# A change to a kernel

A Trainium2 kernel in raw Bass. Each change is traced through the code before it is run; then its result is given, and at the end why.

## The inputs

From the reference program:

~~~python
kernel_name = 'mk_gnn_preln_d4_gnn_r64_4ec2b2'
~~~

The reference program's inputs, by name, type and shape:

~~~text
x: float32 [100000, 32]
src: int32 [25000]
dst: int32 [25000]
edge_attr_16: float32 [25000, 16]
edge_attr_3: float32 [25000, 3]
L0_gnn_mu: float32 [32, 3]
L0_gnn_sigma: float32 [32, 3]
L0_gnn_W: float32 [32, 32]
L0_gnn_b: float32 [32]
L1_gnn_W1: float32 [64, 32, 32]
L1_gnn_R1: float32 [32, 32]
L1_gnn_b1: float32 [32]
L1_gnn_g1: float32 [32]
L1_gnn_be1: float32 [32]
L1_gnn_W2: float32 [64, 32, 32]
L1_gnn_R2: float32 [32, 32]
L1_gnn_b2: float32 [32]
L1_gnn_g2: float32 [32]
L1_gnn_be2: float32 [32]
L1_gnn_W3: float32 [64, 32, 32]
L1_gnn_R3: float32 [32, 32]
L1_gnn_b3: float32 [32]
L1_gnn_g3: float32 [32]
L1_gnn_be3: float32 [32]
L3_gnn_w1a: float32 [48, 96]
L3_gnn_b1a: float32 [96]
L3_gnn_w1b: float32 [96, 96]
L3_gnn_b1b: float32 [96]
L3_gnn_w2a: float32 [128, 48]
L3_gnn_b2a: float32 [48]
L3_gnn_w2b: float32 [48, 32]
L3_gnn_b2b: float32 [32]
~~~

## The kernel

This version passes the check below. Parts that the changes do not touch are left out, as marked.

~~~python
from contextlib import ExitStack
import concourse.bass as bass
from concourse import mybir
F32, BF16, I32 = mybir.dt.float32, mybir.dt.bfloat16, mybir.dt.int32
ACT, ALU, AX = mybir.ActivationFunctionType, mybir.AluOpType, mybir.AxisListType
N, F, E = 100000, 32, 25000
P, Q = 128, 4
BLOCKS = 50
EC = BLOCKS * P
EP = Q * EC
ROWS = EP // P
HR = ROWS // 2
FULL = E // P
REST = E - FULL * P
NB = N // Q // BLOCKS
NP = NB // 4
TW = F + 2
PADROW = N + Q * P
TN = N + Q * P + 32
SLOTS = TN * TW // 2
KS, K3 = 4, 64
# ... lines 22 to 27 stand in the diff
BDS = ["W0", "R1", "R2", "R3"] + [f"w1x{j}" for j in range(3)] + [f"w1e{j}" for j in range(3)] \
    + [f"wcA{j}" for j in range(3)] + [f"wcB{j}" for j in range(3)] + ["w2aA", "w2aB", "w2bA", "w2bB"]
VECS = ["b0", "b1", "b2", "b3", "g1", "g2", "g3", "be1", "be2", "be3", "mu0", "mu1", "mu2", "sg0", "sg1", "sg2",
        "b2aA", "b2aB", "b2b", "bcA", "bcB", "eps", "a0", "c0", "a1", "c1", "a2", "c2", "a3", "c3"]
CONSTS = ["ident", "centre", "mean", "groups", "shift"]
def after(e, sem, n):
    if not isinstance(n, int) or n > 0:
        e.wait_ge(sem, n)
def each_block(e, step):
    for j in (1, 2):
        step(2 * j - 2, 0, j)
        step(2 * j - 1, 1, j)
    with e.Fori(3, BLOCKS // 2 + 1) as j:
        step(2 * j - 2, 0, j)
        step(2 * j - 1, 1, j)
def each_block_ahead(e, head, body):
    head(0, 0, 1)
    for j in (1, 2):
        head(2 * j - 1, 1, j)
        body(2 * j - 2, 0, j)
        head(2 * j, 0, j + 1)
        body(2 * j - 1, 1, j)
    with e.Fori(3, BLOCKS // 2) as j:
        head(2 * j - 1, 1, j)
        body(2 * j - 2, 0, j)
# ... lines 53 to 57 left out
def staged(e, *stages):
# ... lines 59 to 61 left out
        for lag, step in stages:
# ... lines 63 to 75 left out
def ln_centre(pe, s, n, t, i, g):
    after(pe, s["x" + n], i + 1)
    after(pe, s["h" + n], i)
    pe.matmul(t["cen"], g["centre"], t["x"], start=True, stop=True).then_inc(s["cen" + n], 1)
def ln_square(act, s, n, t, i):
    after(act, s["cen" + n], i + 1)
    act.activation(t["sq"], t["cen"], ACT.Square).then_inc(s["sq" + n], 1)
def ln_mean(pe, s, n, t, i, g):
    after(pe, s["sq" + n], i + 1)
    pe.matmul(t["var"], g["mean"], t["sq"], start=True, stop=True).then_inc(s["var" + n], 1)
def ln_root(act, s, n, t, i, g):
    after(act, s["var" + n], i + 1)
    act.activation(t["sd"], t["var"], ACT.Sqrt, bias=g["V"]["eps"]).then_inc(s["sd" + n], 1)
def bc(ap, n):
    return ap.unsqueeze(len(ap.shape)).broadcast_to(list(ap.shape) + [n])
# ... lines 91 to 96 left out
def sems(c, nc, phase, names):
    names = names.split()
    kept = {n: nc.alloc_semaphore(f"{phase}_{n}") for n in names if n[:3] == "got" or n[:4] == "sent"}
    s = {n: c.enter_context(nc.semaphore(f"{phase}_{n}")) for n in names if n not in kept}
    def zero():
        with nc.Block() as block:
            @block.gpsimd
            def _(e):
                for sem in s.values():
                    e.sem_clear(sem)
    c.callback(zero)
    return s | kept
def at(t, i, n=P):
    return t[:, bass.ds(i * n, n)]
def tiles(t, i):
    return t[:, :].rearrange("p (q b) -> p q b", q=Q)[:, :, bass.ds(i, 1)].rearrange("p q b -> p (q b)")
def copy(e, out, in_):
    return e.tensor_scalar(out, in_, 0.0, None, ALU.add)
LN = "x cen sq var sd rs h"
def ln_sems(n):
    return " ".join(a + n for a in LN.split())
def ln_tensor(pe, s, n, t, i, g):
    after(pe, s["x" + n], i + 1)
    after(pe, s["h" + n], i)
    pe.matmul(t["cen"], g["centre"], t["x"], start=True, stop=True).then_inc(s["cen" + n], 1)
    after(pe, s["sq" + n], i + 1)
    pe.matmul(t["var"], g["mean"], t["sq"], start=True, stop=True).then_inc(s["var" + n], 1)
def ln_scalar(act, s, n, t, i, g):
    after(act, s["cen" + n], i + 1)
    act.activation(t["sq"], t["cen"], ACT.Square).then_inc(s["sq" + n], 1)
    after(act, s["var" + n], i + 1)
    act.activation(t["sd"], t["var"], ACT.Sqrt, bias=g["V"]["eps"]).then_inc(s["sd" + n], 1)
# ... lines 129 to 133 left out
def stage_indices(e, s, st, k, j, table, i):
    e.tensor_copy(st[:, k, :], tiles(table, i)).then_inc(s[f"stg{k}"], 1)
    e.wait_ge(s[f"stg{k}"], 1)
    after(e, s[f"stg{k}"], j)
def gather(e, s, st, k, j, i, table, src, dst, used):
    after(e, used, i - 1)
    stage_indices(e, s, st, k, j, table, i)
    for q in range(Q):
        e.indirect_dma_start(dst[:, k, q, :], None, src, bass.IndirectOffsetOnAxis(ap=st[:, k, q:q + 1], axis=0)).then_inc(s[f"got{k}"], 16)
GATHER = "stg0 stg1 got0 got1"
def scan_phase(nc, g, tag, arrays):
    same, first, carry = g["same"], g["first"], g["carry"]
    n = len(arrays)
    with ExitStack() as c:
        s = sems(c, nc, tag, "scan x c copied")
# ... lines 149 to 170 left out
def setup(nc, g):
    a, V, BD, sb, psum = g["a"], g["V"], g["BD"], g["sb"], g["psum"]
    same, last, first, MSG, ident = g["same"], g["last"], g["first"], g["MSG"], g["ident"]
    srcflat, sameflat, lastflat = g["srcflat"], g["sameflat"], g["lastflat"]
    HS, HDW = g["HS"], g["HDW"][:, :, :, :].rearrange("p b w c -> p (b w c)")
    with ExitStack() as c:
        s = sems(c, nc, "in", "const clear zero idx idxw wts vec tails attr wide table pads xin0 xin1 xcp xout0 xout1 rowsf "
# ... lines 178 to 192 left out
        pt = psum(c, "pt", [P, 2, P])
# ... lines 194 to 389 left out
def degrees(nc, g):
    a, sb, psum, MSG, ident = g["a"], g["sb"], g["psum"], g["MSG"], g["ident"]
    scan_phase(nc, g, "cnt", [MSG])
    with ExitStack() as c:
        s = sems(c, nc, "deg", "fix eidx flat rows tr cnt pairs sd rd stg0 stg1 sent0 sent1")
        cr = sb(c, "cr", [HR, 2, P])
        pt = psum(c, "pt", [P, 2, P])
# ... lines 397 to 436 left out
            def step(i, k, j):
                after(e, s[f"sent{k}"], 64 * (j - 1))
                e.tensor_copy(pv[:, k], pairs[:, bass.ds(i, 1)].rearrange("p b q w -> p (b q) w")).then_inc(s[f"stg{k}"], 1)
                e.tensor_copy(st[:, k, :], tiles(g["slotI"], i)).then_inc(s[f"stg{k}"], 1)
                e.wait_ge(s[f"stg{k}"], 1)
                after(e, s[f"stg{k}"], 2 * j)
                for q in range(Q):
                    e.indirect_dma_start(slots, bass.IndirectOffsetOnAxis(ap=st[:, k, q:q + 1], axis=0), pv[:, k, q, :], None,
                                         bounds_check=SLOTS - 1, oob_is_err=False).then_inc(s[f"sent{k}"], 16)
# ... lines 446 to 448 left out
def layer0(nc, g):
    a, V, BD, sb, psum, ident = g["a"], g["V"], g["BD"], g["sb"], g["psum"], g["ident"]
    with ExitStack() as c:
        s = sems(c, nc, "l0", "const " + GATHER + " stf0 stf1 sts0 sts1 sent row0 row1 att0 att1 " + ln_sems("e")
                 + " xt gau g2 g3 ex m mw mwc sc eq cb ld ld2 ld3 addi sum av pad zi")
        xd = psum(c, "xd", [P, P])
# ... lines 455 to 457 left out
        gx, st, ss = sb(c, "gx", [P, 2, Q, F]), sb(c, "st", [P, 2, Q], I32), sb(c, "ss", [P, 2, Q], I32)
        x, sq, sd, h, m = (sb(c, n, [P, P]) for n in ("x", "sq", "sd", "h", "m"))
        att, gq, gs = sb(c, "att", [P, 2, P, 3]), sb(c, "gq", [P, 3, P]), sb(c, "gs", [P, P])
        row, S = sb(c, "row", [P, 2, Q * P]), sb(c, "S", [P, Q, Q * P])
        junk, sc, cb, ld = sb(c, "junk", [P, Q * P]), sb(c, "sc", [P, Q]), sb(c, "cb", [P, Q]), sb(c, "ld", [P, Q])
        mw, av, ai = sb(c, "mw", [P, Q, F]), sb(c, "av", [P, 2, Q, TW]), sb(c, "ai", [P, 2, Q], I32)
# ... lines 464 to 513 left out
        def _(e):
            def head(i, k, j):
                after(e, s[f"got{k}"], 64 * j)
                after(e, s["xe"], i)
                e.transpose(xd[:, :], gx[:, k, :, :], ident).then_inc(s["xt"], 1)
                ln_tensor(e, s, "e", t, i, g)
            def body(i, k, j):
# ... lines 521 to 531 left out
        def _(e):
            def head(i, k, j):
# ... lines 534 to 544 left out
            def body(i, k, j):
                after(e, s["mw"], i + 1)
                after(e, s["sum"], i)
                e.copy(mw[:, :, :], pw[:, :].rearrange("p (q f) -> p q f", q=Q)).then_inc(s["mwc"], 1)
                after(e, s["sum"], i + 1)
                after(e, s["sent"], 64 * (i - 1))
                e.wait_ge(s["pad"], 1)
                e.copy(av[:, k, :, 0:F], pe_[:, :, :]).then_inc(s["av"], 1)
            each_block_ahead(e, head, body)
        @block.vector
        def _(e):
            e.memset(av[:, :, :, :], 0.0).then_inc(s["pad"], 1)
            e.wait_ge(s["const"], 32)
            def head(i, k, j):
# ... lines 559 to 568 left out
            def body(i, k, j):
# ... lines 570 to 590 left out
def place(nc, g):
    V, sb, psum, ident, HS, HDW = g["V"], g["sb"], g["psum"], g["ident"], g["HS"], g["HDW"]
    with ExitStack() as c:
        s = sems(c, nc, "pl", GATHER + " stgd0 stgd1 tb0 tb1 xs0 xs1 xo0 xo1 yo0 yo1 et zt tc gc ptr hc " + ln_sems("e") + " " + ln_sems("z"))
        pxe, pxz = psum(c, "pxe", [P, 2, P]), psum(c, "pxz", [P, NB])
        cene, vare = psum(c, "cene", [P, 2 * P]), psum(c, "vare", [P, 2 * P])
        cenz, varz = psum(c, "cenz", [P, NB]), psum(c, "varz", [P, NB])
        gx, st = sb(c, "gx", [P, 2, 2, Q, TW]), sb(c, "st", [P, 2, 2, Q], I32)
        gc = sb(c, "gc", [P, 2, Q, F])
        tb, tc = sb(c, "tb", [NP, 2, Q, 4, TW]), sb(c, "tc", [NP, 4, Q, F])
        xe, sqe, sde, he = sb(c, "xe", [P, 2, 2 * P]), sb(c, "sqe", [P, 2 * P]), sb(c, "sde", [P, 2 * P]), sb(c, "he", [P, 2 * P])
        xz, sqz, sdz, hz = sb(c, "xz", [P, 2, NB]), sb(c, "sqz", [P, NB]), sb(c, "sdz", [P, NB]), sb(c, "hz", [P, 2, NB])
        tab = g["table"][0:N, :].rearrange("(q b p n) w -> b p q (n w)", q=Q, b=BLOCKS, p=NP)
        def te(k):
            return {"x": xe[:, k], "cen": cene[:, :], "sq": sqe[:, :], "var": vare[:, :], "sd": sde[:, :], "rs": sde[:, :], "h": he[:, :]}
# ... lines 606 to 670 left out
        def _(e):
            def step(i, k, j):
# ... lines 673 to 679 left out
                copy(e, tiles(g["cntS"], i), gx[:, k, 0, :, F + 1]).then_inc(s["ptr"], 1)
# ... lines 681 to 684 left out
                copy(e, HDW[:, bass.ds(i, 1)].rearrange("p b w c -> p (b w) c"), bc_first(he[:, P:2 * P], 2)).then_inc(s["hc"], 1)
            each_block(e, step)
    with ExitStack() as c:
        s = sems(c, nc, "ds", "m z sd r")
# ... lines 689 to 698 left out
            e.tensor_tensor(g["dinvS"][:, :], z[:, 0], z[:, 1], ALU.mult)
# ... lines 700 to 703 left out
def spline(nc, g, l):
    a, V, BD, sb, psum, ident = g["a"], g["V"], g["BD"], g["sb"], g["psum"], g["ident"]
    HS, MSG, basis = g["HS"], g["MSG"], g["basis"]
    with ExitStack() as c:
        s = sems(c, nc, f"sp{l}", "w " + GATHER + " yi0 yi1 yo0 yo1 ex ev lk ey hs hsd t1 t4 cf tt ttc y prod red m mw "
                 "zh zr zv zl zy st ag")
        px, pt = psum(c, "px", [P, P]), psum(c, "ptm", [P, P])
        ptt = psum(c, "ptt", [P, Q, P])
        py = [psum(c, f"py{n}", [P, 512]) for n in range(2)]
        pm, pz = psum(c, "pm", [P, P]), psum(c, "pz", [P, NB])
        Wl = sb(c, "Wl", [P, 16, F])
        gx, st = sb(c, "gx", [P, 2, Q, F]), sb(c, "st", [P, 2, Q], I32)
        v, lk, hs = sb(c, "v", [P, P]), sb(c, "lk", [P, P]), sb(c, "hs", [P, P])
# ... lines 717 to 726 left out
        def _(e):
# ... lines 728 to 730 left out
            def load(i, k, j):
                after(e, s["zy"], i - 1)
                e.dma_start(yz[:, k], g["yf"][bass.ds(i + (l - 1) * BLOCKS, 1)].rearrange("b p c -> (b p) c")).then_inc(s[f"yi{k}"], 16)
            def store(i, k, j):
                after(e, s["zy"], i + 1)
                e.dma_start(g["yf"][bass.ds(i + l * BLOCKS, 1)].rearrange("b p c -> (b p) c"), zv[:, k]).then_inc(s[f"yo{k}"], 16)
# ... lines 737 to 740 left out
        def _(e):
            e.wait_ge(s["w"], 64)
            def head(i, k, j):
                if l > 1:
# ... lines 745 to 747 left out
                    e.matmul(px[:, :], gx[:, k, :, :], ident, start=False, stop=True).then_inc(s["ex"], 1)
# ... lines 749 to 753 left out
                e.transpose(pt[:, :], hs[:, :], ident).then_inc(s["t1"], 1)
# ... lines 755 to 758 left out
            def body(i, k, j):
                after(e, s["ttc"], i + 1)
                for q in range(Q):
                    after(e, s["prod"], Q * i + q - 1)
                    e.matmul(py[q % 2][:, :], TT[:, k, q, :], Wl[:, :, :], start=True, stop=True).then_inc(s["y"], 1)
                after(e, s["red"], Q * (i + 1))
                after(e, s["mw"], i)
                e.transpose(pm[:, :], msg[:, :, :], ident).then_inc(s["m"], 1)
            each_block_ahead(e, head, body)
        @block.scalar
        def _(e):
            def head(i, k, j):
                after(e, s[f"yi{k}"], 16 * j)
                e.activation(yz[:, k], yz[:, k], ACT.Identity, bias=C, scale=A).then_inc(s["zh"], 1)
                if l > 1:
                    after(e, s["ex"], i + 1)
                    after(e, s["ey"], i)
                    e.activation(v[:, :], px[:, :], ACT.Identity, bias=V[f"b{l - 1}"]).then_inc(s["ev"], 1)
# ... lines 777 to 780 left out
                if l > 1:
# ... lines 782 to 784 left out
                    e.activation(hs[:, :], lk[:, :], ACT.Identity, bias=C, scale=A).then_inc(s["hs"], 1)
                after(e, s["tt"], i + 1)
                after(e, s["y"], Q * (i - 1))
                e.copy(TT[:, k], ptt[:, :, :]).then_inc(s["ttc"], 1)
            each_block(e, head)
        @block.vector
        def _(e):
            def head(i, k, j):
                if l > 1:
# ... lines 794 to 797 left out
                    e.tensor_tensor(lk[:, :], lk[:, :], at(HS, i), ALU.add).then_inc(s["ey"], 1)
                else:
                    after(e, s["t1"], i)
                    copy(e, hs[:, :], at(HS, i)).then_inc(s["hs"], 1)
                b0, b1, b2 = (basis[:, d].rearrange("p (q b) k -> p q b k", q=Q)[:, :, bass.ds(i, 1)].rearrange("p q b k -> p (q b) k") for d in range(3))
                after(e, s["prod"], Q * (i - 1))
                e.tensor_tensor(cf[:, k], bc(b1, KS), bc_mid(b0, KS), ALU.mult).then_inc(s["cf"], 1)
                if l > 1:
                    after(e, s["hs"], i + 1)
                    copy(e, at(HS, i), hs[:, :]).then_inc(s["hsd"], 1)
                after(e, s["t1"], i + 1)
                after(e, s["tt"], i)
                e.tensor_tensor(T4[:, :, :, :], bc_mid(pt[:, :].rearrange("p (q f) -> p q f", q=Q), KS), bc(b2, F), ALU.mult).then_inc(s["t4"], 1)
# ... lines 811 to 816 left out
                e.bn_stats(g["stats"][:, bass.ds(i, 1), :].rearrange("p b c -> p (b c)"), zv[:, k]).then_inc(s["st"], 1)
            def body(i, k, j):
                after(e, s["cf"], i + 1)
                after(e, s["m"], i)
                for q in range(Q):
# ... lines 822 to 824 left out
                    e.tensor_tensor(prod[:, q % 2], py[q % 2][:, :].rearrange("p (k f) -> p k f", f=F),
                                    bc(cf[:, k, q].rearrange("p a b -> p (a b)"), F), ALU.mult).then_inc(s["prod"], 1)
# ... lines 827 to 829 left out
                copy(e, at(MSG, i), pm[:, :]).then_inc(s["mw"], 1)
            each_block_ahead(e, head, body)
            e.wait_ge(s["st"], BLOCKS)
            e.bn_aggr(g["agg"][:, 0:2], g["stats"][:, :, :].rearrange("p b (t c) -> p (b t) c", c=3)).then_inc(s["ag"], 1)
def run_end(nc, g, l):
    V, BD, sb, psum, ident = g["V"], g["BD"], g["sb"], g["psum"], g["ident"]
# ... lines 836 to 842 stand in the diff
        f = sb(c, "f", [P, 8])
        block = c.enter_context(nc.Block())
        def hdw(i):
            return HDW[:, bass.ds(i, 1)].rearrange("p b w c -> p (b w) c")
        @block.sync
        def _(e):
            def store(i, k, j):
                after(e, s["ag"], i + 1)
                e.dma_start(g["runs"][0:EP, :].rearrange("(q b p) f -> b p q f", q=Q, b=BLOCKS)[bass.ds(i, 1)].rearrange("b p q f -> (b p) q f"),
                            ag[:, k]).then_inc(s[f"r{k}"], 16)
            each_block(e, store)
            for k in range(2):
                e.wait_ge(s[f"r{k}"], 16 * (BLOCKS // 2))
        @block.tensor
        def _(e):
# ... lines 858 to 864 stand in the diff
                e.matmul(px[:, :, :], BD[f"R{l}"], hdw(i), start=True, stop=False, skip_group_check=True)
                e.matmul(px[:, 0, :], ag[:, k, :, :], ident, start=False, stop=True, skip_group_check=True).then_inc(s["x"], 1)
            staged(e, (0, rows), (1, states))
            e.wait_ge(s["f"], 1)
            e.matmul(pg[:, :], g["groups"], f[:, 0:2], start=True, stop=True).then_inc(s["p"], 1)
        @block.scalar
        def _(e):
            def body(i, k, j):
                after(e, s["x"], i + 1)
                after(e, s["y"], i - 1)
                e.activation(v[:, k], px[:, :, :], ACT.Identity, bias=V[f"b{l}"]).then_inc(s["v"], 1)
            each_block(e, body)
# ... lines 877 to 879 left out
        def _(e):
            def carried(i, k, j):
                after(e, s["t"], i - 1)
                e.scalar_tensor_tensor(mt[:, k, :], at(g["first"], i), g["carry"][:, 0:1], at(MSG, i), ALU.mult, ALU.add).then_inc(s["mt"], 1)
            def means(i, k, j):
# ... lines 885 to 891 stand in the diff
                    e.scalar_tensor_tensor(v[:, k], v[:, k], SLOPE, v[:, k], ALU.mult, ALU.max).then_inc(s["lk"], 1)
            def states(i, k, j):
                if l < 3:
                    after(e, s["lk"], i + 1)
                e.tensor_tensor(hdw(i), v[:, k], hdw(i), ALU.add).then_inc(s["y"], 1)
            def ends(i, k, j):
                after(e, s["y"], i + 1)
                after(e, s["st"], 2 * i)
                e.tensor_tensor(ym[:, :, :], hdw(i), bc_first(at(g["last"], i), 2), ALU.mult).then_inc(s["ym"], 1)
            def statistics(i, k, j):
                after(e, s["ym"], i + 1)
                for w in range(2):
                    e.bn_stats(stats[:, w, bass.ds(i, 1), :].rearrange("p b c -> p (b c)"), ym[:, w, :]).then_inc(s["st"], 1)
            staged(e, (3, leaky), (1, means), (3, states), (0, carried), (3, ends), (3, statistics))
            e.wait_ge(s["st"], 2 * BLOCKS)
            for w in range(2):
                e.bn_aggr(sums[:, w, :], stats[:, w].rearrange("p b (t c) -> p (b t) c", c=3)).then_inc(s["n"], 1)
            e.wait_ge(s["n"], 2)
            for w, (mean, var) in enumerate(((sums[:, 0, 0:1], sums[:, 0, 1:2]), (sums[:, 1, 0:1], sums[:, 1, 1:2]))):
                e.scalar_tensor_tensor(var, mean, mean, var, ALU.mult, ALU.add).then_inc(s["n"], 1)
            e.wait_ge(s["n"], 4)
            e.tensor_tensor(f[:, 2:4], sums[:, 0, :], sums[:, 1, :], ALU.subtract).then_inc(s["n"], 1)
# ... lines 914 to 920 left out
            e.tensor_scalar(f[:, 4:6], pg[:, :], 1.0 / N, None, ALU.mult).then_inc(s["q"], 1)
# ... lines 922 to 936 left out
            flat = HDW[:, :, :, :].rearrange("p b w c -> p (b w c)")
            e.tensor_scalar(flat, flat, V[f"a{l}"], V[f"c{l}"], ALU.mult, ALU.add).then_inc(s["norm"], 1)
def xsd_block(g, i):
    return g["xsd"][bass.ds(i, 1)].rearrange("b p c -> (b p) c")
# ... lines 941 to 947 stand in the diff
        v, hn, hm = sb(c, "v", [P, P]), sb(c, "hn", [P, P]), sb(c, "hm", [P, Q, F])
        x, sq, sd, h = sb(c, "x", [P, 2, 2 * P]), sb(c, "sq", [P, 2 * P]), sb(c, "sd", [P, 2 * P]), sb(c, "h", [P, 2 * P])
        xi = sb(c, "xi", [P, 2, 2 * P])
        def te(k):
            return {"x": x[:, k], "cen": cen[:, :], "sq": sq[:, :], "var": var[:, :], "sd": sd[:, :], "rs": sd[:, :], "h": h[:, :]}
        block = c.enter_context(nc.Block())
        @block.gpsimd
        def _(e):
            each_block(e, lambda i, k, j: gather(e, s, st, k, j, i, g["ptrI"], g["runs"], gx, s["ex"]))
# ... lines 957 to 1025 stand in the diff
        def _(e):
            def store(i, k, j):
                after(e, s["ag"], i + 1)
                e.dma_start(g["runs"][0:EP, :].rearrange("(q b p) f -> b p q f", q=Q, b=BLOCKS)[bass.ds(i, 1)].rearrange("b p q f -> (b p) q f"),
                            ag[:, k]).then_inc(s[f"r{k}"], 16)
            each_block(e, store)
            for k in range(2):
# ... lines 1033 to 1063 stand in the diff
        s = sems(c, nc, f"hg{n}", GATHER + " t hs hm m mw")
        pt, pm = psum(c, "pt", [P, P]), psum(c, "pm", [P, P])
        gx, st, hm = sb(c, "gx", [P, 2, Q, F]), sb(c, "st", [P, 2, Q], I32), sb(c, "hm", [P, Q, F])
        block = c.enter_context(nc.Block())
        @block.gpsimd
        def _(e):
            def step(i, k, j):
                after(e, s["hm"], i - 1)
                gather(e, s, st, k, j, i, g["ptrI"], g["runs"], gx, s["t"])
            each_block(e, step)
        @block.tensor
        def _(e):
            def step(i, k, j):
                after(e, s[f"got{k}"], 64 * j)
                after(e, s["hs"], i)
                e.transpose(pt[:, :], gx[:, k, :, :], ident).then_inc(s["t"], 1)
                after(e, s["hm"], i + 1)
                after(e, s["mw"], i)
                e.transpose(pm[:, :], hm[:, :, :], ident).then_inc(s["m"], 1)
            each_block(e, step)
        @block.vector
        def _(e):
            def step(i, k, j):
                after(e, s[f"got{k}"], 64 * j)
                after(e, s["m"], i)
                e.tensor_tensor(hm[:, :, :], gx[:, k], bc(tiles(g["dinvS"], i), F), ALU.mult).then_inc(s["hm"], 1)
                after(e, s["t"], i + 1)
                e.tensor_tensor(at(HS, i), pt[:, :], at(HS, i), ALU.add).then_inc(s["hs"], 1)
                after(e, s["m"], i + 1)
                copy(e, at(MSG, i), pm[:, :]).then_inc(s["mw"], 1)
            each_block(e, step)
def dense_end(nc, g):
    V, BD, sb, psum, ident = g["V"], g["BD"], g["sb"], g["psum"], g["ident"]
    with ExitStack() as c:
        s = sems(c, nc, "de", "yi0 yi1 xi0 xi1 oo0 oo1 y3 ab ga gb o ov o2 ot oc " + ln_sems("1") + " " + ln_sems("2"))
        cen1, var1, cen2, var2 = (psum(c, n, [P, NB]) for n in ("cen1", "var1", "cen2", "var2"))
        pa, pb, po = psum(c, "pa", [P, NB]), psum(c, "pb", [P, NB]), psum(c, "po", [P, NB])
        pt = psum(c, "pt", [NP, 4, P])
        y, xi, x = (g["MSG"][:, 2 * n * NB:2 * (n + 1) * NB].rearrange("p (k c) -> p k c", k=2) for n in range(3))
# ... lines 1103 to 1105 left out
        def t1(k):
# ... lines 1107 to 1112 left out
        def _(e):
            def load(i, k, j):
                after(e, s["x2"], i - 1)
                e.dma_start(y[:, k], g["yf"][bass.ds(i + 3 * BLOCKS, 1)].rearrange("b p c -> (b p) c")).then_inc(s[f"yi{k}"], 16)
                e.dma_start(xi[:, k], g["x0f"][bass.ds(i, 1)].rearrange("b p c -> (b p) c")).then_inc(s[f"xi{k}"], 16)
            def store(i, k, j):
                after(e, s["oc"], i + 1)
                e.dma_start(outv[bass.ds(i, 1)].rearrange("b p q w -> (b p) q w"), ot[:, k].rearrange("p q n f -> p q (n f)")).then_inc(s[f"oo{k}"], 16)
# ... lines 1121 to 1124 left out
        def _(e):
            def rows(i, k, j):
                after(e, s["o2"], i + 1)
                after(e, s["oc"], i)
                for n in range(4):
                    mm = e.transpose(pt[:, n, :], o[:, n * NP:(n + 1) * NP], ident)
                mm.then_inc(s["ot"], 1)
            def hidden(i, k, j):
                after(e, s["h2"], i + 1)
                after(e, s["gb"], i)
                e.matmul(pa[:, :], BD["w2aA"], sq2[:, :], start=True, stop=True)
                e.matmul(pb[:, :], BD["w2aB"], sq2[:, :], start=True, stop=True).then_inc(s["ab"], 1)
            def result(i, k, j):
                after(e, s["ga"], i + 1)
                after(e, s["gb"], i + 1)
                after(e, s["ov"], i)
                e.matmul(po[:, :], BD["w2bA"], ga[:, :], start=True, stop=False)
                e.matmul(po[:, :], BD["w2bB"], gb[:, :], start=False, stop=True).then_inc(s["o"], 1)
# ... lines 1143 to 1150 left out
        def _(e):
            def norm(i, k, j):
                after(e, s[f"yi{k}"], 16 * j)
                e.activation(y[:, k], y[:, k], ACT.Identity, bias=V["c3"], scale=V["a3"]).then_inc(s["y3"], 1)
# ... lines 1155 to 1160 left out
            def rows(i, k, j):
                after(e, s["ot"], i + 1)
                after(e, s[f"oo{k}"], 16 * (j - 1))
                e.copy(ot[:, k].rearrange("p q n f -> p n q f"), pt[:, :, :].rearrange("p n (q f) -> p n q f", q=Q)).then_inc(s["oc"], 1)
            def hidden(i, k, j):
                after(e, s["ab"], i + 1)
                after(e, s["o"], i)
                e.activation(ga[:, :], pa[:, :], ACT.Relu, bias=V["b2aA"]).then_inc(s["ga"], 1)
                e.activation(gb[:, :], pb[:, :], ACT.Relu, bias=V["b2aB"]).then_inc(s["gb"], 1)
            def result(i, k, j):
                after(e, s["o"], i + 1)
                after(e, s["ot"], i)
                e.activation(o[:, :], po[:, :], ACT.Identity, bias=V["b2b"]).then_inc(s["ov"], 1)
            staged(e, (0, norm),
                   (1, square1),
                   (4, rows),
                   (1, lambda i, k, j: ln_root(e, s, "1", t1(k), i, g)),
                   (3, hidden),
                   (2, square2),
                   (3, result),
                   (2, lambda i, k, j: ln_root(e, s, "2", t2(k), i, g)))
        @block.vector
        def _(e):
            def enter(i, k, j):
                after(e, s[f"xi{k}"], 16 * j)
                after(e, s["y3"], i + 1)
                e.tensor_tensor(y[:, k], xi[:, k], y[:, k], ALU.add).then_inc(s["x1"], 1)
            def hops(i, k, j):
                after(e, s["h1"], i + 1)
                after(e, s["o2"], i - 1)
                e.scalar_tensor_tensor(x[:, k], sq1[:, :], 0.25, y[:, k], ALU.mult, ALU.add).then_inc(s["x2"], 1)
            def result(i, k, j):
                after(e, s["ov"], i + 1)
                e.tensor_tensor(o[:, :], o[:, :], x[:, k], ALU.add).then_inc(s["o2"], 1)
            staged(e, (1, lambda i, k, j: ln_vector(e, s, "1", t1(k), i)),
                   (0, enter),
                   (3, result),
                   (1, hops),
                   (2, lambda i, k, j: ln_vector(e, s, "2", t2(k), i)))
# ... lines 1200 to 1206 stand in the diff
        gx, st = sb(c, "gx", [P, 2, Q, F]), sb(c, "st", [P, 2, Q], I32)
        hs, x, xi = sb(c, "hs", [P, P]), sb(c, "x", [P, 2, 2 * P]), sb(c, "xi", [P, 2, 2 * P])
        sq, sd, h = sb(c, "sq", [P, 2 * P]), sb(c, "sd", [P, 2 * P]), sb(c, "h", [P, 2 * P])
        atr, atf, h1 = sb(c, "atr", [P, 2, Q, F]), sb(c, "atf", [P, P]), sb(c, "h1", [P, 3, P])
        def te(k):
            return {"x": x[:, k], "cen": cen[:, :], "sq": sq[:, :], "var": var[:, :], "sd": sd[:, :], "rs": sd[:, :], "h": h[:, :]}
        block = c.enter_context(nc.Block())
        @block.gpsimd
        def _(e):
            each_block(e, lambda i, k, j: gather(e, s, st, k, j, i, g["ptrI"], g["runs"], gx, s["t"]))
        @block.sync
# ... lines 1218 to 1246 stand in the diff
                for n in range(3):
# ... lines 1248 to 1294 stand in the diff
        s = sems(c, nc, "nm", "bias xi0 xi1 mt t ag p g0 o ov o2 ot oc stg0 stg1 sent0 sent1")
        pt, ph = psum(c, "pt", [P, 2, P]), psum(c, "ph", [P, 2, P])
        po, pr = psum(c, "po", [P, P]), psum(c, "pr", [P, P])
        mt, ag, x = sb(c, "mt", [P, 2, P]), sb(c, "ag", [P, 2, Q, F]), sb(c, "x", [P, 2, 2 * P])
# ... lines 1299 to 1302 left out
        def _(e):
            def load(i, k, j):
                after(e, s["o2"], i - 1)
                e.dma_start(x[:, k], xsd_block(g, i)).then_inc(s[f"xi{k}"], 16)
            each_block(e, load)
        @block.gpsimd
        def _(e):
            def step(i, k, j):
                after(e, s["oc"], i + 1)
                after(e, s[f"sent{k}"], 64 * (j - 1))
                stage_indices(e, s, st, k, j, g["outI"], i)
                for q in range(Q):
                    e.indirect_dma_start(g["out"], bass.IndirectOffsetOnAxis(ap=st[:, k, q:q + 1], axis=0), ot[:, k, q, :], None,
                                         bounds_check=N - 1, oob_is_err=False).then_inc(s[f"sent{k}"], 16)
            each_block(e, step)
            for k in range(2):
# ... lines 1319 to 1330 stand in the diff
                for w, name in enumerate(("w2aA", "w2aB")):
# ... lines 1332 to 1379 stand in the diff
        def dram(name, shape, dt=F32):
            return nc.dram_tensor(name, shape, dt, kind="Internal").ap()
        used = {}
        def unique(name):
# ... lines 1384 to 1387 left out
        def psum(c, name, shape):
            return c.enter_context(nc.psum_tensor(unique(name), shape, F32))
# ... lines 1390 to 1400 left out
        g["HS"], g["MSG"] = sb(top, "HS", [P, EC]), sb(top, "MSG", [P, EC])
        g["HDW"] = sb(top, "HDW", [P, BLOCKS, 2, P])
        g["basis"] = sb(top, "basis", [P, 3, ROWS, KS])
        for n in ("srcE", "dstE", "lastE", "cntE", "cntS", "rcE", "dinvD", "dinvS"):
# ... lines 1405 to 1460 left out
~~~

## The check

Each version is built for the chip and then run in the instruction-level simulator with its race detector on. The run must end, and the outputs must be finite and agree with the reference within bounds. A version can fail by a data race, a semaphore race, a deadlock, NaN or inf, wrong values, a read of memory that it has not written, or a refusal by the build. The simulator fills memory that was never written with NaN and refuses most reads of bytes that still belong to an earlier tile. The race detector takes semaphore waits and drains, with what follows from them, as order. Queue order serves between TensorE's matmuls and transposes, except in the row-tile case below; on another engine it does not order a compute instruction's write after an earlier compute instruction's read, whatever the distance. It also counts as data races, when nothing orders them, two engines on one PSUM bank and 32-partition quadrant, reads included; two matmuls from different row tiles of one tiling mode into one bank and quadrant; and two Pool instructions in which different Q7 cores both read or both write the same 16 partitions, the cores being counted from each operand's start partition. A wait on an engine's compute instruction covers its earlier compute instructions. Most reads of SBUF or PSUM bytes last written under another tensor's name are refused, padding included.

## Change 1, to the kernel above

~~~diff
--- before.py
+++ after.py
@@ -22,6 +22,7 @@
 DE, DH, DI = 16, 96, 48
 LN_EPS = BN_EPS = 1e-5
 SLOPE = 0.01
+BANK = 512
 CH = 10
 XP = 125
 NT = N // XP // CH
@@ -836,7 +837,7 @@
     HDW, MSG, agg = g["HDW"], g["MSG"], g["agg"]
     with ExitStack() as c:
         s = sems(c, nc, f"re{l}", "mt t ag r0 r1 x v lk y ym st norm p q f n")
-        pt, px, pg = psum(c, "pt", [P, 2, Q, F]), psum(c, "px", [P, 2, P]), psum(c, "pg", [P, 2])
+        pt, px, pg = psum(c, "pt", [P, 2, BANK]), psum(c, "px", [P, 2, P]), psum(c, "pg", [P, 2])
         mt, ag = sb(c, "mt", [P, 2, P]), sb(c, "ag", [P, 2, Q, F])
         v, ym = sb(c, "v", [P, 2, 2, P]), sb(c, "ym", [P, 2, P])
         stats, sums = sb(c, "st2", [P, 2, BLOCKS, 6]), sb(c, "sums", [P, 2, 2])
@@ -858,7 +859,7 @@
             def rows(i, k, j):
                 after(e, s["mt"], i + 1)
                 after(e, s["ag"], i - 1)
-                e.transpose(pt[:, k].rearrange("p q f -> p (q f)"), mt[:, k, :], ident).then_inc(s["t"], 1)
+                e.transpose(pt[:, k, 0:P], mt[:, k, :], ident).then_inc(s["t"], 1)
             def states(i, k, j):
                 after(e, s["ag"], i + 1)
                 after(e, s["v"], i)
@@ -885,7 +886,7 @@
                 after(e, s["t"], i + 1)
                 after(e, s[f"r{k}"], 16 * (j - 1))
                 after(e, s["x"], i - 1)
-                e.tensor_tensor(ag[:, k], pt[:, k], bc(tiles(g["rcE"], i), F), ALU.mult).then_inc(s["ag"], 1)
+                e.tensor_tensor(ag[:, k], pt[:, k, 0:P].rearrange("p (q f) -> p q f", q=Q), bc(tiles(g["rcE"], i), F), ALU.mult).then_inc(s["ag"], 1)
             def leaky(i, k, j):
                 after(e, s["v"], i + 1)
                 if l < 3:
@@ -941,7 +942,7 @@
 def hops_start(nc, g):
     V, BD, sb, psum, ident, HS, HDW, MSG = g["V"], g["BD"], g["sb"], g["psum"], g["ident"], g["HS"], g["HDW"], g["MSG"]
     with ExitStack() as c:
-        s = sems(c, nc, "hp", GATHER + " xi0 xi1 xo0 xo1 ex ev ey hn xd hc hd t1 hm m mw " + ln_sems("e"))
+        s = sems(c, nc, "hp", GATHER + " xi0 xi1 xo0 xo1 ex ev ey hn hc t1 hm m mw " + ln_sems("e"))
         px, pt, pm = psum(c, "px", [P, P]), psum(c, "pt", [P, P]), psum(c, "pm", [P, P])
         cen, var = psum(c, "cen", [P, 2 * P]), psum(c, "var", [P, 2 * P])
         gx, st = sb(c, "gx", [P, 2, Q, F]), sb(c, "st", [P, 2, Q], I32)
@@ -957,69 +958,81 @@
         @block.sync
         def _(e):
             def load(i, k, j):
-                after(e, s["xe"], 2 * (i - 1))
+                after(e, s["xe"], i - 1)
                 e.dma_start(xi[:, k], xsd_block(g, i)).then_inc(s[f"xi{k}"], 16)
             def store(i, k, j):
-                after(e, s["xe"], 2 * (i + 1))
-                after(e, s["cene"], i + 1)
+                after(e, s["xe"], i + 1)
                 e.dma_start(xsd_block(g, i), x[:, k]).then_inc(s[f"xo{k}"], 16)
             each_block_ahead(e, load, store)
             for k in range(2):
                 e.wait_ge(s[f"xo{k}"], 16 * (BLOCKS // 2))
         @block.tensor
         def _(e):
-            def step(i, k, j):
+            def sources(i, k, j):
                 after(e, s[f"got{k}"], 64 * j)
                 after(e, s["ev"], i)
                 e.matmul(px[:, :], BD["R3"], at(HS, i), start=True, stop=False)
                 e.matmul(px[:, :], gx[:, k, :, :], ident, start=False, stop=True).then_inc(s["ex"], 1)
-                after(e, s["xe"], 2 * (i + 1))
-                ln_tensor(e, s, "e", te(k), i, g)
+            def rows(i, k, j):
                 after(e, s["he"], i + 1)
                 after(e, s["hm"], i)
                 e.transpose(pt[:, :], h[:, 0:P], ident).then_inc(s["t1"], 1)
+            def messages(i, k, j):
                 after(e, s["hm"], i + 1)
                 after(e, s["mw"], i)
                 e.transpose(pm[:, :], hm[:, :, :], ident).then_inc(s["m"], 1)
-            each_block(e, step)
+            staged(e, (1, lambda i, k, j: ln_centre(e, s, "e", te(k), i, g)),
+                   (0, sources),
+                   (2, rows),
+                   (1, lambda i, k, j: ln_mean(e, s, "e", te(k), i, g)),
+                   (2, messages))
         @block.scalar
         def _(e):
-            def step(i, k, j):
+            def layer(i, k, j):
                 after(e, s["ex"], i + 1)
                 after(e, s["ey"], i)
                 e.activation(v[:, :], px[:, :], ACT.Identity, bias=V["b3"]).then_inc(s["ev"], 1)
+            def norm(i, k, j):
                 after(e, s["ey"], i + 1)
+                after(e, s["xe"], i)
                 e.activation(hn[:, :], v[:, :], ACT.Identity, bias=V["c3"], scale=V["a3"]).then_inc(s["hn"], 1)
-                ln_scalar(e, s, "e", te(k), i, g)
-            each_block(e, step)
+            staged(e, (1, lambda i, k, j: ln_square(e, s, "e", te(k), i)),
+                   (0, layer),
+                   (0, norm),
+                   (1, lambda i, k, j: ln_root(e, s, "e", te(k), i, g)))
         @block.vector
         def _(e):
-            def step(i, k, j):
-                after(e, s[f"xi{k}"], 16 * j)
-                after(e, s[f"xo{k}"], 16 * (j - 1))
-                e.tensor_tensor(x[:, k, P:2 * P], xi[:, k, P:2 * P], HDW[:, bass.ds(i, 1), 0, :].rearrange("p b c -> p (b c)"), ALU.add).then_inc(s["xe"], 1)
+            def layer(i, k, j):
                 after(e, s["ev"], i + 1)
                 after(e, s["hn"], i)
                 e.tensor_tensor(v[:, :], v[:, :], at(HS, i), ALU.add).then_inc(s["ey"], 1)
+            def messages(i, k, j):
+                after(e, s["t1"], i + 1)
+                after(e, s["m"], i)
+                e.tensor_tensor(hm[:, :, :], pt[:, :].rearrange("p (q f) -> p q f", q=Q), bc(tiles(g["dinvS"], i), F), ALU.mult).then_inc(s["hm"], 1)
+            def residual(i, k, j):
+                after(e, s[f"xi{k}"], 16 * j)
+                after(e, s[f"xo{k}"], 16 * (j - 1))
+                e.tensor_tensor(x[:, k, P:2 * P], xi[:, k, P:2 * P], HDW[:, bass.ds(i, 1), 0, :].rearrange("p b c -> p (b c)"), ALU.add)
                 after(e, s["hn"], i + 1)
                 e.tensor_tensor(x[:, k, 0:P], xi[:, k, 0:P], hn[:, :], ALU.add).then_inc(s["xe"], 1)
+            def states(i, k, j):
                 after(e, s["t1"], i)
                 after(e, s["hc"], i)
                 ln_vector(e, s, "e", te(k), i)
+            def keep(i, k, j):
                 after(e, s["he"], i + 1)
                 copy(e, at(HS, i), h[:, 0:P])
                 copy(e, HDW[:, bass.ds(i, 1), 0, :].rearrange("p b c -> p (b c)"), h[:, P:2 * P]).then_inc(s["hc"], 1)
-                after(e, s["t1"], i + 1)
-                after(e, s["m"], i)
-                e.tensor_tensor(hm[:, :, :], pt[:, :].rearrange("p (q f) -> p q f", q=Q), bc(tiles(g["dinvS"], i), F), ALU.mult).then_inc(s["hm"], 1)
+            def write(i, k, j):
                 after(e, s["m"], i + 1)
                 copy(e, at(MSG, i), pm[:, :]).then_inc(s["mw"], 1)
-            each_block(e, step)
+            staged(e, (3, write), (0, layer), (2, messages), (0, residual), (1, states), (1, keep))
 def hop_end(nc, g, n):
     sb, psum, ident, HDW, MSG = g["sb"], g["psum"], g["ident"], g["HDW"], g["MSG"]
     with ExitStack() as c:
         s = sems(c, nc, f"he{n}", "mt t ag r0 r1 x y")
-        pt, px = psum(c, "pt", [P, Q, F]), psum(c, "px", [P, P])
+        pt, px = psum(c, "pt", [P, 2, BANK]), psum(c, "px", [P, 2, BANK])
         mt, ag = sb(c, "mt", [P, 2, P]), sb(c, "ag", [P, 2, Q, F])
         block = c.enter_context(nc.Block())
         @block.sync
@@ -1033,31 +1046,30 @@
                 e.wait_ge(s[f"r{k}"], 16 * (BLOCKS // 2))
         @block.tensor
         def _(e):
-            def head(i, k, j):
+            def rows(i, k, j):
                 after(e, s["mt"], i + 1)
-                after(e, s["ag"], i)
-                e.transpose(pt[:, :, :].rearrange("p q f -> p (q f)"), mt[:, k], ident).then_inc(s["t"], 1)
-            def body(i, k, j):
+                after(e, s["ag"], i - 1)
+                e.transpose(pt[:, k, 0:P], mt[:, k], ident).then_inc(s["t"], 1)
+            def states(i, k, j):
                 after(e, s["ag"], i + 1)
-                after(e, s["y"], i)
-                e.transpose(px[:, :], ag[:, k, :, :], ident).then_inc(s["x"], 1)
-            each_block_ahead(e, head, body)
+                after(e, s["y"], i - 1)
+                e.transpose(px[:, k, 0:P], ag[:, k, :, :], ident).then_inc(s["x"], 1)
+            staged(e, (0, rows), (1, states))
         @block.vector
         def _(e):
-            def mt_block(i, k):
+            def carried(i, k, j):
                 after(e, s["t"], i - 1)
                 e.scalar_tensor_tensor(mt[:, k], at(g["first"], i), g["carry"][:, 0:1], at(MSG, i), ALU.mult, ALU.add).then_inc(s["mt"], 1)
-            def head(i, k, j):
-                mt_block(i, k)
+            def sums(i, k, j):
                 after(e, s["t"], i + 1)
                 after(e, s[f"r{k}"], 16 * (j - 1))
                 after(e, s["x"], i - 1)
-                e.tensor_tensor(ag[:, k], pt[:, :, :], bc(tiles(g["dinvD"], i), F), ALU.mult).then_inc(s["ag"], 1)
-            def body(i, k, j):
+                e.tensor_tensor(ag[:, k], pt[:, k, 0:P].rearrange("p (q f) -> p q f", q=Q), bc(tiles(g["dinvD"], i), F), ALU.mult).then_inc(s["ag"], 1)
+            def states(i, k, j):
                 after(e, s["x"], i + 1)
                 d = HDW[:, bass.ds(i, 1), 0, :].rearrange("p b c -> p (b c)")
-                e.tensor_tensor(d, px[:, :], d, ALU.add).then_inc(s["y"], 1)
-            each_block_ahead(e, head, body)
+                e.tensor_tensor(d, px[:, k, 0:P], d, ALU.add).then_inc(s["y"], 1)
+            staged(e, (0, carried), (1, sums), (3, states))
 def hop_gather(nc, g, n):
     sb, psum, ident, HS, MSG = g["sb"], g["psum"], g["ident"], g["HS"], g["MSG"]
     with ExitStack() as c:
@@ -1200,7 +1212,7 @@
 def edge_mlp(nc, g):
     V, BD, sb, psum, ident, HS, HDW, MSG = g["V"], g["BD"], g["sb"], g["psum"], g["ident"], g["HS"], g["HDW"], g["MSG"]
     with ExitStack() as c:
-        s = sems(c, nc, "em", GATHER + " xi0 xi1 xo0 xo1 at0 at1 pad t hs xd hc att atc j h1 m mw " + ln_sems("e"))
+        s = sems(c, nc, "em", GATHER + " xi0 xi1 xo0 xo1 at0 at1 pad t hs hc att atc j h1 m mw " + ln_sems("e"))
         px, pat = psum(c, "px", [P, P]), psum(c, "pat", [P, P])
         cen, var = psum(c, "cen", [P, 2 * P]), psum(c, "var", [P, 2 * P])
         pj, pm = psum(c, "pj", [P, 3, P]), psum(c, "pm", [P, 2, P])
@@ -1218,29 +1230,28 @@
         def _(e):
             e.wait_ge(s["pad"], 2)
             def load(i, k, j):
-                after(e, s["xe"], 2 * (i - 1))
+                after(e, s["xe"], i - 1)
                 e.dma_start(xi[:, k], xsd_block(g, i)).then_inc(s[f"xi{k}"], 16)
                 after(e, s["att"], i - 1)
                 e.dma_start(atr[:, k, :, 0:DE], g["attr16"].rearrange("(q b p) d -> b p q d", q=Q, b=BLOCKS)[bass.ds(i, 1)]
                             .rearrange("b p q d -> (b p) q d")).then_inc(s[f"at{k}"], 16)
             def store(i, k, j):
-                after(e, s["xe"], 2 * (i + 1))
-                after(e, s["cene"], i + 1)
+                after(e, s["xe"], i + 1)
                 e.dma_start(xsd_block(g, i), x[:, k]).then_inc(s[f"xo{k}"], 16)
             each_block_ahead(e, load, store)
             for k in range(2):
                 e.wait_ge(s[f"xo{k}"], 16 * (BLOCKS // 2))
         @block.tensor
         def _(e):
-            def step(i, k, j):
+            def sources(i, k, j):
+                after(e, s[f"got{k}"], 64 * j)
+                after(e, s["hs"], i)
+                e.transpose(px[:, :], gx[:, k, :, :], ident).then_inc(s["t"], 1)
+            def attributes(i, k, j):
                 after(e, s[f"at{k}"], 16 * j)
                 after(e, s["atc"], i)
                 e.transpose(pat[:, :], atr[:, k, :, :], ident).then_inc(s["att"], 1)
-                after(e, s[f"got{k}"], 64 * j)
-                after(e, s["hs"], i)
-                e.transpose(px[:, :], gx[:, k, :, :], ident).then_inc(s["t"], 1)
-                after(e, s["xe"], 2 * (i + 1))
-                ln_tensor(e, s, "e", te(k), i, g)
+            def hidden(i, k, j):
                 after(e, s["he"], i + 1)
                 after(e, s["atc"], i + 1)
                 after(e, s["h1"], i)
@@ -1248,47 +1259,62 @@
                     e.matmul(pj[:, n, :], BD[f"w1x{n}"], h[:, 0:P], start=True, stop=False)
                     mm = e.matmul(pj[:, n, :], BD[f"w1e{n}"], atf[:, :], start=False, stop=True)
                 mm.then_inc(s["j"], 1)
+            def messages(i, k, j):
                 after(e, s["h1"], i + 1)
                 after(e, s["mw"], i)
                 for w, name in enumerate(("wcA", "wcB")):
                     for n in range(3):
                         mm = e.matmul(pm[:, w, :], BD[f"{name}{n}"], h1[:, n, :], start=(n == 0), stop=(n == 2))
                 mm.then_inc(s["m"], 1)
-            each_block(e, step)
+            staged(e, (1, lambda i, k, j: ln_centre(e, s, "e", te(k), i, g)),
+                   (0, sources),
+                   (2, hidden),
+                   (1, attributes),
+                   (1, lambda i, k, j: ln_mean(e, s, "e", te(k), i, g)),
+                   (2, messages))
         @block.scalar
         def _(e):
-            def step(i, k, j):
+            def attributes(i, k, j):
                 after(e, s["att"], i + 1)
                 after(e, s["j"], i)
                 e.copy(atf[:, :], pat[:, :]).then_inc(s["atc"], 1)
-                ln_scalar(e, s, "e", te(k), i, g)
+            def hidden(i, k, j):
                 after(e, s["j"], i + 1)
                 after(e, s["m"], i)
                 e.activation(h1[:, :, :], pj[:, :, :], ACT.Relu).then_inc(s["h1"], 1)
-            each_block(e, step)
+            staged(e, (1, lambda i, k, j: ln_square(e, s, "e", te(k), i)),
+                   (2, hidden),
+                   (1, attributes),
+                   (1, lambda i, k, j: ln_root(e, s, "e", te(k), i, g)))
         @block.vector
         def _(e):
             e.memset(atr[:, :, :, :], 0.0).then_inc(s["pad"], 1)
             e.wait_ge(s["pad"], 1)
             e.memset(atr[:, :, :, DE:DE + 1], 1.0).then_inc(s["pad"], 1)
-            def step(i, k, j):
-                d = HDW[:, bass.ds(i, 1), 0, :].rearrange("p b c -> p (b c)")
+            def d(i):
+                return HDW[:, bass.ds(i, 1), 0, :].rearrange("p b c -> p (b c)")
+            def sources(i, k, j):
+                after(e, s["t"], i + 1)
+                after(e, s["xe"], i)
+                e.tensor_tensor(hs[:, :], px[:, :], at(HS, i), ALU.add).then_inc(s["hs"], 1)
+            def residual(i, k, j):
                 after(e, s[f"xi{k}"], 16 * j)
                 after(e, s[f"xo{k}"], 16 * (j - 1))
-                e.scalar_tensor_tensor(x[:, k, P:2 * P], d, 0.25, xi[:, k, P:2 * P], ALU.mult, ALU.add).then_inc(s["xe"], 1)
-                after(e, s["t"], i + 1)
-                e.tensor_tensor(hs[:, :], px[:, :], at(HS, i), ALU.add).then_inc(s["hs"], 1)
+                e.scalar_tensor_tensor(x[:, k, P:2 * P], d(i), 0.25, xi[:, k, P:2 * P], ALU.mult, ALU.add)
                 after(e, s["hs"], i + 1)
                 e.scalar_tensor_tensor(x[:, k, 0:P], hs[:, :], 0.25, xi[:, k, 0:P], ALU.mult, ALU.add).then_inc(s["xe"], 1)
+            def states(i, k, j):
                 after(e, s["j"], i)
                 after(e, s["hc"], i)
                 ln_vector(e, s, "e", te(k), i)
+            def keep(i, k, j):
                 after(e, s["he"], i + 1)
-                copy(e, d, h[:, P:2 * P]).then_inc(s["hc"], 1)
+                copy(e, d(i), h[:, P:2 * P]).then_inc(s["hc"], 1)
+            def write(i, k, j):
                 after(e, s["m"], i + 1)
                 copy(e, at(MSG, i), pm[:, 0, :])
                 copy(e, at(HS, i), pm[:, 1, :]).then_inc(s["mw"], 1)
-            each_block(e, step)
+            staged(e, (3, write), (0, sources), (0, residual), (1, states), (1, keep))
 def node_mlp(nc, g):
     V, BD, sb, psum, ident, HDW = g["V"], g["BD"], g["sb"], g["psum"], g["ident"], g["HDW"]
     with ExitStack() as c:
@@ -1319,12 +1345,13 @@
                 e.wait_ge(s[f"sent{k}"], 64 * (BLOCKS // 2))
         @block.tensor
         def _(e):
-            def step(i, k, j):
+            def means(i, k, j):
                 after(e, s["mt"], 2 * (i + 1))
                 after(e, s["ag"], i)
                 for w in range(2):
                     mm = e.transpose(pt[:, w, :], mt[:, w, :], ident)
                 mm.then_inc(s["t"], 1)
+            def hidden(i, k, j):
                 after(e, s["ag"], i + 1)
                 after(e, s["g0"], 2 * i)
                 d = HDW[:, bass.ds(i, 1), 0, :].rearrange("p b c -> p (b c)")
@@ -1332,48 +1359,54 @@
                     e.matmul(ph[:, w, :], BD[name], d, start=True, stop=False)
                     mm = e.matmul(ph[:, w, :], ag[:, w, :, :], ident, start=False, stop=True)
                 mm.then_inc(s["p"], 1)
+            def result(i, k, j):
                 after(e, s["g0"], 2 * (i + 1))
                 after(e, s["ov"], i)
                 e.matmul(po[:, :], BD["w2bA"], gh[:, 0, :], start=True, stop=False)
                 e.matmul(po[:, :], BD["w2bB"], gh[:, 1, :], start=False, stop=True).then_inc(s["o"], 1)
+            def rows(i, k, j):
                 after(e, s["o2"], i + 1)
                 after(e, s["oc"], i)
                 e.transpose(pr[:, :], o2[:, :], ident).then_inc(s["ot"], 1)
-            each_block(e, step)
+            staged(e, (1, hidden), (0, means), (2, rows), (1, result))
         @block.scalar
         def _(e):
             e.wait_ge(s["bias"], 2)
-            def step(i, k, j):
+            def hidden(i, k, j):
                 after(e, s["p"], i + 1)
                 after(e, s["o"], i)
                 for w in range(2):
                     e.activation(gh[:, w, :], ph[:, w, :], ACT.Relu, bias=bias[:, w:w + 1]).then_inc(s["g0"], 1)
+            def result(i, k, j):
                 after(e, s["o"], i + 1)
                 after(e, s["o2"], i)
                 e.activation(o[:, :], po[:, :], ACT.Identity, bias=V["b2b"]).then_inc(s["ov"], 1)
+            def rows(i, k, j):
                 after(e, s["ot"], i + 1)
                 after(e, s[f"sent{k}"], 64 * (j - 1))
                 e.copy(ot[:, k], pr[:, :].rearrange("p (q f) -> p q f", q=Q)).then_inc(s["oc"], 1)
-            each_block(e, step)
+            staged(e, (1, hidden), (2, rows), (1, result))
         @block.vector
         def _(e):
             e.tensor_tensor(bias[:, 0:1], V["b2aA"], V["bcA"], ALU.add).then_inc(s["bias"], 1)
             e.tensor_tensor(bias[:, 1:2], V["b2aB"], V["bcB"], ALU.add).then_inc(s["bias"], 1)
-            def step(i, k, j):
+            def carried(i, k, j):
                 after(e, s["t"], i)
                 for w, m in enumerate((g["MSG"], g["HS"])):
                     e.scalar_tensor_tensor(mt[:, w, :], at(g["first"], i), g["carry"][:, w:w + 1], at(m, i), ALU.mult, ALU.add).then_inc(s["mt"], 1)
+            def means(i, k, j):
                 after(e, s["t"], i + 1)
                 after(e, s["p"], i)
                 r = tiles(g["rcE"], i)
                 for w in range(2):
                     ins = e.tensor_tensor(ag[:, w], pt[:, w, :].rearrange("p (q f) -> p q f", q=Q), bc(r, F), ALU.mult)
                 ins.then_inc(s["ag"], 1)
+            def result(i, k, j):
                 after(e, s["ov"], i + 1)
                 after(e, s[f"xi{k}"], 16 * j)
                 after(e, s["ot"], i)
                 e.tensor_tensor(o2[:, :], o[:, :], x[:, k, P:2 * P], ALU.add).then_inc(s["o2"], 1)
-            each_block(e, step)
+            staged(e, (0, carried), (0, means), (1, result))
 def build(nc, a, out):
     top = ExitStack()
     with top:
~~~

### Trace

1. The hunks in order.
- `BANK = 512`: one 2 KiB bank of fp32.
- run_end: `pt` becomes `[P, 2, BANK]`; its writer and reader use `pt[:, k, 0:P]`.
- hops_start: semaphores `xd`, `hd` dropped; `xe` rises once per block instead of twice; the `cene` wait leaves `store`; three engines become `staged`; `norm` gains `after(xe, i)`.
- hop_end: `pt`, `px` become `[P, 2, BANK]` indexed by k; the waits on `ag` and `y` drop to i - 1; `staged`.
- edge_mlp: `xd` dropped; the same `xe` and `cene` changes; `sources` gains `after(xe, i)`; `staged`.
- node_mlp: steps split into stages; waits unchanged.

2. Meaning of `staged`. Its body is mostly left out. `for lag, step in stages` and the dense_end use show that trip t runs each stage, in listed order, on block t - lag. The trips below use that. `ln_vector` is also left out.

3. PSUM space and shapes. run_end: `pt` 4096 bytes per partition, `px` 1024, `pg` 8: four banks of eight even if each tensor starts a bank. hop_end: 2 + 2 banks. Slots k = 0 and k = 1 lie 2048 bytes apart, so columns 0:128 of each fall in different banks if the tensor starts on a bank boundary. The allocator's placement is not printed. `pt[:, k, 0:P]` is [128, 128]; the rearrange gives [128, 4, 32], matching `ag[:, k]`.

4. run_end. `rows(i)` writes slot k after `ag >= i - 1`, so `means(i - 2)`, the last reader of that slot, is complete. `means(i)` reads after `t >= i + 1`. The Trainium skill, "PSUM — Partial Sum Buffer", states that two engines on one bank and quadrant collide even at different columns. `rows(i + 1)` and `means(i)` now touch different banks. Closed.

5. hops_start, deadlock. Trip t: PE centre(t-1), sources(t), rows(t-2), mean(t-1), messages(t-2). ACT square(t-1), layer(t), norm(t), root(t-1). DVE write(t-3), layer(t), messages(t-2), residual(t), states(t-1), keep(t-1).
- centre(t-1) needs `xe >= t` (residual, trip t-1) and `he >= t-1` (states(t-2), trip t-1): earlier trip.
- sources(t) needs `ev >= t`, earlier trip. ACT layer(t) follows; DVE write(t-3) needs `m >= t-2`, earlier trip; DVE layer(t) follows ACT layer(t).
- rows(t-2) needs `he >= t-1` and `hm >= t-2`, both earlier trip. DVE messages(t-2) follows it.
- norm(t) needs `ey >= t+1` and `xe >= t`; residual(t) follows norm(t).
- mean(t-1) follows square, root follows mean, states(t-1) needs `t1 >= t-1` from rows(t-2) of this trip.
- PE messages(t-2) needs `mw >= t-2` from write(t-3), first in this DVE trip.
No cycle. `load(i)` needs `xe >= i - 1`; residual(i) needs store(i-2), which needs `xe >= i - 1` and is issued before load(i): the chain resolves. The last store waits `xe >= 50`, which 50 increments reach.

6. hops_start, hazards.
- `xe` on the second add only: a wait on a compute instruction covers the engine's earlier compute instructions, so both halves of `x[:, k]` are covered for the store and for centre.
- Removed `cene` wait: does residual(i) overwrite `x[:, k]` before centre(i-2) has read it? residual(i) waits `hn >= i + 1` only before its second add; the first add needs earlier order. DVE layer(i) has already waited `ev >= i + 1`, ACT layer(i) waited `ex >= i + 1`, and sources(i) comes after centre(i-1) on PE. That covers centre(i-2). Closed.
- `hn`: norm(i) overwrites after `xe >= i`, the add of residual(i-1). `v`: ACT layer(i) waits `ey >= i`, but norm(i-1) also reads `v` on ACT. Is that write ordered? ACT layer(i) waits `ex >= i + 1`; sources(i) follows centre(i-1), which waited `xe >= i`; residual(i-1) waited `hn >= i`. The lag supplies the order.
- `sq`: square(i) follows centre(i), later on PE than mean(i-1). `var`: mean(i) follows centre(i), which waited `he >= i`, after states(i-1). `sd`: root(i) inherits the same wait through `var`. `cen`: same line.
- `h`: states(i) waits `t1 >= i` and `hc >= i`. `HS` block i: keep(i) writes after `he >= i + 1`, which descends from residual(i), norm(i), `ey` and `ex`. HDW block i is read by residual(i), covered through `xe`.
- `pt` waits `hm >= i`, `pm` waits `mw >= i`, `hm` waits `m >= i`. All closed.

7. hop_end. PE trip t: rows(t), states(t-1). DVE: carried(t), sums(t-1), states(t-3). PE states(t-1) needs `ag >= t` (sums(t-1), same trip) and `y >= t-2` (DVE states(t-3), same trip, after sums). DVE states(t-3) needs `x >= t-2`, given in PE trip t-2. sums(t-1) needs `x >= t-2` and `t >= t`, earlier trips. At t = 1: states(0) waits `y >= -1`, skipped. At the tail, PE states(49) needs `y >= 48`: states(47) needs `x >= 48`, available. `px[:, k]` is rewritten after the reader of block i-2; the reader of i-1 sits in the other bank. `pt` likewise through `ag >= i - 1`. No fault.

8. edge_mlp. PE: centre(t-1), sources(t), hidden(t-2), attributes(t-1), mean(t-1), messages(t-2). ACT: square(t-1), hidden(t-2), attributes(t-1), root(t-1). DVE: write(t-3), sources(t), residual(t), states(t-1), keep(t-1).
- hidden(t-2) needs `he >= t-1`, `atc >= t-1`, `h1 >= t-2`: all earlier trip. ACT hidden(t-2) needs `m >= t-2`, earlier trip. ACT attributes(t-1) needs `j >= t-1`, this trip. messages(t-2) needs `mw >= t-2`, this trip's first DVE stage.
- The sync queue: load(i) waits `att >= i - 1`, attributes(i-2) in PE trip i-1; it precedes store(i-1). residual(i-1) needs store(i-3) only. attributes(i-2) follows sources(i-1) and centre(i-2), neither needing load(i). No cycle.
- `x[:, k]`: DVE sources(i) waits `t >= i + 1`, after centre(i-1) on PE. `hs`: new `after(xe, i)`. `h`: `j >= i`, `hc >= i`. `d(i)` is read by residual(i) before keep(i), through `he`. `HS` block i is read by sources(i), rewritten by write(i) after `m >= i + 1`. Closed.

9. node_mlp. PE: hidden(t-1), means(t), rows(t-2), result(t-1). ACT: hidden(t-1), rows(t-2), result(t-1). DVE: carried(t), means(t), result(t-1). PE means(t) needs carried(t), which needs `t >= t`, earlier trip. DVE means(t) needs `p >= t`, this trip's first PE stage. rows(t-2) needs `o2 >= t-1` and `oc >= t-2`, earlier trip. ACT hidden needs `o >= t-1`, earlier trip. DVE result(t-1) needs `ov >= t`, `ot >= t-1`, both reachable. load(i) waits `o2 >= i - 1`, no cycle. Every buffer keeps its waits.

10. Weighing. No printed wait is unsatisfiable and each reuse has a semaphore chain. The riskiest new accesses are the write of `v` in ACT `layer` and the first add into `x[:, k]`; both close through `ln_centre` standing ahead of `sources` with `after(pe, s["x" + n], i + 1)`. The bank placement and the bodies of `staged` and `ln_vector` are not printed. The forecast is a pass.

Verdict before the run: it passes the check (chance of passing: 80 in 100).

### Result

The version passed the check.

## Why change 1 passed

A near version failed with a data race:

~~~text
PsumBankConflict: PSUM bank conflict (core 0): DVE READ(pt_8) and the earlier PE WRITE(pt_8) both use PSUM bank 0, partitions 0-31, and nothing orders them: the earlier instruction is PE instruction #4737 and engine DVE is only synchronized with PE instructions through #4736.
Prior Instruction I-9332 :  PE Matmult wait:S[he1_mt]>=2 out=[dt.float32@pt_8_set+128:[[256, 128], [1, 128]]] in=[dt.float32@consts_set:[[640, 128], [1, 128]], dt.float32@mt_4_set+128:[[256, 128], [1, 128]]] start_tensor_calc=True stop_tensor_calc=True is_transpose=True tile_size=(128, 128) tile_position=(0, 0)  update:S[he1_t]++1
[cut]
~~~

From that version to this one (the hunks that bear on the fault; 3 others are left out):

~~~diff
--- before.py
+++ after.py
@@ -23,4 +23,5 @@
 LN_EPS = BN_EPS = 1e-5
 SLOPE = 0.01
+BANK = 512
 CH = 10
 XP = 125
@@ -1032,5 +1033,5 @@
     with ExitStack() as c:
         s = sems(c, nc, f"he{n}", "mt t ag r0 r1 x y")
-        pt, px = psum(c, "pt", [P, 2, Q, F]), psum(c, "px", [P, 2, P])
+        pt, px = psum(c, "pt", [P, 2, BANK]), psum(c, "px", [P, 2, BANK])
         mt, ag = sb(c, "mt", [P, 2, P]), sb(c, "ag", [P, 2, Q, F])
         block = c.enter_context(nc.Block())
@@ -1049,9 +1050,9 @@
                 after(e, s["mt"], i + 1)
                 after(e, s["ag"], i - 1)
-                e.transpose(pt[:, k].rearrange("p q f -> p (q f)"), mt[:, k], ident).then_inc(s["t"], 1)
+                e.transpose(pt[:, k, 0:P], mt[:, k], ident).then_inc(s["t"], 1)
             def states(i, k, j):
                 after(e, s["ag"], i + 1)
                 after(e, s["y"], i - 1)
-                e.transpose(px[:, k], ag[:, k, :, :], ident).then_inc(s["x"], 1)
+                e.transpose(px[:, k, 0:P], ag[:, k, :, :], ident).then_inc(s["x"], 1)
             staged(e, (0, rows), (1, states))
         @block.vector
@@ -1064,9 +1065,9 @@
                 after(e, s[f"r{k}"], 16 * (j - 1))
                 after(e, s["x"], i - 1)
-                e.tensor_tensor(ag[:, k], pt[:, k], bc(tiles(g["dinvD"], i), F), ALU.mult).then_inc(s["ag"], 1)
+                e.tensor_tensor(ag[:, k], pt[:, k, 0:P].rearrange("p (q f) -> p q f", q=Q), bc(tiles(g["dinvD"], i), F), ALU.mult).then_inc(s["ag"], 1)
             def states(i, k, j):
                 after(e, s["x"], i + 1)
                 d = HDW[:, bass.ds(i, 1), 0, :].rearrange("p b c -> p (b c)")
-                e.tensor_tensor(d, px[:, k], d, ALU.add).then_inc(s["y"], 1)
+                e.tensor_tensor(d, px[:, k, 0:P], d, ALU.add).then_inc(s["y"], 1)
             staged(e, (0, carried), (1, sums), (3, states))
 def hop_gather(nc, g, n):
~~~

The weakest place is hop_end, where `rows`, besides its `mt` wait, now waits only `after(e, s["ag"], i - 1)`, so `rows(i + 1)` can run alongside `sums(i)`. The Trainium skill, "PSUM — Partial Sum Buffer", gives the rule: two engines on one bank and 32-partition quadrant collide even at disjoint columns. The line that keeps it right is `psum(c, "pt", [P, 2, BANK])`, which puts the slots 2048 bytes apart.

In the near version `pt` was `[P, 2, Q, F]`, 1024 bytes, both slots in bank 0. I-9332 writes `pt_8_set+128` on `he1_mt>=2`: that is `rows(1)`, slot 1. `sums` is the only VectorE reader of `pt`, and every later `sums` waits `t >= 2`, which covers `rows(1)`; so the read is `sums(0)` on slot 0, which waits only `t >= 1`, while the `ag` wait of `rows(1)` is 0 and is skipped. `px` as `[P, 2, P]` would collide likewise, TensorE `states(i)` against VectorE `states(i - 1)` (not run).

The earlier passing kernel also had a one-bank `pt` in run_end. There `(1, means)` is listed before `(0, carried)`, so the `mt` wait of `rows(i + 1)` covers `means(i)`. hop_end lists `(0, carried)` before `(1, sums)` and loses that cover.

On a chip. No chip run of this version is shown, and a pass in the simulator leaves that open.

The trace in hindsight. Step 7 decided it, with step 3's 2048-byte spacing: the reader of block i - 1 sits in the other bank. Step 10 ranked `v` and `x[:, k]` riskiest; the near run failed on hop_end's `pt`.

One false phrase, step 8: "residual(i-1) needs store(i-3) only". It also waits on load(i-1) through `xi{k}` and on `hs >= i`; neither needs load(i), so no cycle follows.

Step 2 inferred `staged` from a mostly left-out body, and steps 5 to 9 rest on that; steps 5, 6 and 8 also rest on the left-out `ln_vector`; step 3 on unprinted placement. The pass settles these for the simulator.

To carry over. When a TensorE write into a double-buffered PSUM tensor has its wait loosened from the previous reader to the one before, compute the byte distance between the two slots. Under 2048 bytes per partition they can share a bank, and a semaphore chain must then order the write of one slot against the read of the other.
